# A change to a kernel

A Trainium2 kernel in raw Bass. Each change is traced through the code before it is run; then its result is given, and at the end why.

## The inputs

From the reference program:

~~~python
kernel_name = 'mk_conv_seq_d4_conv_nchw128_a60b3b'
~~~

The reference program's inputs, by name, type and shape:

~~~text
x: float32 [16, 128, 56, 56]
L0_conv_pos_w: float32 [128, 1, 3, 3]
L0_conv_pos_b: float32 [128]
L0_conv_ln1_g: float32 [128]
L0_conv_ln1_b: float32 [128]
L0_conv_qkv_w: float32 [128, 384]
L0_conv_qkv_b: float32 [384]
L0_conv_lepe_w: float32 [128, 1, 5, 5]
L0_conv_lepe_b: float32 [128]
L0_conv_wo_w: float32 [128, 128]
L0_conv_wo_b: float32 [128]
L0_conv_ln2_g: float32 [128]
L0_conv_ln2_b: float32 [128]
L0_conv_mlp_w1: float32 [128, 384]
L0_conv_mlp_b1: float32 [384]
L0_conv_mlp_w2: float32 [384, 128]
L0_conv_mlp_b2: float32 [128]
L1_conv_w_tm: float32 [4, 128, 3, 3]
L1_conv_b_tm: float32 [4]
L1_conv_w_tr: float32 [2, 128, 3, 3]
L1_conv_b_tr: float32 [2]
L1_conv_w_dcn: float32 [128, 128, 3, 3]
L1_conv_gn_gamma: float32 [128]
L1_conv_gn_beta: float32 [128]
L2_conv_w1: float32 [2, 8, 16, 16]
L2_conv_b1: float32 [2, 8, 16]
L2_conv_w2: float32 [2, 8, 16, 16]
L2_conv_b2: float32 [2, 8, 16]
L3_conv_w1: float32 [128, 1, 3, 3]
L3_conv_b1: float32 [128]
L3_conv_p1: float32 [128, 128, 1, 1]
L3_conv_pb1: float32 [128]
L3_conv_w2: float32 [128, 1, 3, 3]
L3_conv_b2: float32 [128]
L3_conv_p2: float32 [128, 128, 1, 1]
L3_conv_pb2: float32 [128]
~~~

## The kernel

This version passes the check below. Parts that the changes do not touch are left out, as marked.

~~~python
from contextlib import ExitStack, contextmanager
import concourse.bass as bass
from concourse import mybir
F32 = mybir.dt.float32
BF16 = mybir.dt.bfloat16
I32 = mybir.dt.int32
I16 = mybir.dt.int16
U32 = mybir.dt.uint32
ALU = mybir.AluOpType
ACT = mybir.ActivationFunctionType
AX = mybir.AxisListType
C = 128
# ... lines 13 to 16 left out
NCK = H // CH_ROWS
# ... lines 18 to 22 left out
def at(i):
    return START + i
# ... lines 25 to 35 left out
GROUPS = 3
# ... lines 37 to 47 left out
def sample_phase(nc, B, x_img, tables, d, out_img, peak_d):
    with ExitStack() as ctx:
# ... lines 50 to 71 left out
        smp = sb("smp", [TP, GROUPS, 3, C])
# ... lines 73 to 101 left out
        S = {n: sem(n) for n in names}
# ... lines 103 to 122 left out
        group = lambda b, t, g: (b * TILES + t) * GROUPS + g
# ... lines 124 to 147 left out
        def ring(q, j, t, g):
            n = (j * TILES + t) * GROUPS + g
            return n % NG, q * (2 * TILES * GROUPS // NG) + n // NG
# ... lines 151 to 205 left out
        def _(pool):
# ... lines 207 to 210 left out
            def period(p, q, j, tiles, table, fold):
                if tiles:
# ... lines 213 to 215 left out
                    for t in range(TILES):
                        rows = slice(0, rows_in(t))
                        for g in range(GROUPS):
# ... lines 219 to 226 left out
        def _(dve):
# ... lines 228 to 272 left out
            def lerp(p, q, j, t, g):
# ... lines 274 to 277 left out
                dve.wait_ge(S["turned"], at(n - GROUPS + 1))
# ... lines 279 to 309 left out
            def norm(f, j, k):
                px = slice(k * PIECE, (k + 1) * PIECE)
                dve.wait_ge(s_xin[k % 2], 32 * f + 16 * (k // 2) + 16)
                dve.sem_inc(S["issue"], 1)
                dve.scalar_tensor_tensor(out=img[:, j, px], in0=img[:, j, px], scalar=stat[:, 7:8], in1=xin[:, k % 2], op0=ALU.mult, op1=ALU.add).then_inc(S["gn"], 1)
# ... lines 315 to 350 left out
            def period(p, q, j, tiles, table, fold):
                f, o = p - 1, 1 - j
                for t in range(TILES):
# ... lines 354 to 378 left out
                    if fold and NORM_SLOT <= t < NORM_SLOT + 2:
                        for k in range(2):
                            norm(f, o, 2 * (t - NORM_SLOT) + k)
# ... lines 382 to 587 left out
                n = KXG[m][1] * H
                act.wait_ge(S["l1"], at(MX * f + m + 1))
                act.wait_ge(S["l2"], at(MX * f + m))
                act.activation(hid[:, 0, 0:n], p_fold[0][:, 0:n], ACT.Relu, bias=V["b1r"])
                act.activation(hid[:, 1, 0:n], p_fold[1][:, 0:n], ACT.Relu, bias=V["b1i"]).then_inc(S["relu1"], 1)
            def mix_value(f, p, m, table):
                n = KXG[m][1] * H
                if table:
                    act.wait_ge(S["offs"], at(p + 2))
                act.wait_ge(S["l2"], at(MX * f + m + 1))
                act.wait_ge(S["im"], at(MX * f + m))
                act.activation(val[:, 0, 0:n], p_prod[0][:, 0:n], ACT.Identity, bias=V["b2r"])
                act.activation(val[:, 1, 0:n], p_prod[1][:, 0:n], ACT.Identity, bias=V["b2i"]).then_inc(S["val"], 1)
            def store(f, j):
                act.wait_ge(S["prodc"], at(GR * (f + 1)))
                act.dma_start(out_img[bass.ds(f, 1)].rearrange("o c n -> (o c) n"), img[:, j, :]).then_inc(S["stored"], 16)
            def period(p, q, j, tiles, table, fold):
                f, o = p - 1, 1 - j
                for t in range(TILES):
                    if tiles:
                        copy_samples(p, j, t, 0)
                    if fold and MIX + 1 <= t < MIX + 1 + MX:
                        mix_value(f, p, t - MIX - 1, table)
                    if tiles:
                        copy_samples(p, j, t, 1)
                        copy_samples(p, j, t, 2)
                    if fold and t == 1:
                        root(f)
                    if table:
                        if t == 0:
                            pad(p + 1)
                        if ROWS_SLOT <= t < ROWS_SLOT + NCK:
                            copy_rows(p + 1, t - ROWS_SLOT)
                        for v in cells_at(t):
                            for u in range(2):
                                copy_cells(p + 1, 2 * v + u)
                    if fold and NORM_SLOT <= t < NORM_SLOT + 2:
                        for k in range(2):
                            positive(f, o, 2 * (t - NORM_SLOT) + k)
                    if fold:
                        for name, g in folds(t):
                            copy_turned(f, name, g)
                    if fold and MIX <= t < MIX + MX:
                        mix_relu(f, t - MIX)
                    if fold and t == END_SLOT:
                        store(f, o)
                    if tiles and t % CHUNK == CHUNK - 1:
                        result(p, j, t // CHUNK, CHUNK * TP, fold)
                    elif tiles and t == TILES - 1:
                        result(p, j, t // CHUNK, LAST, fold)
            pad(0)
            for c in range(NCK):
                copy_rows(0, c)
            for u in range(CELLS):
                copy_cells(0, u)
            over_periods(act, period)
            act.wait_ge(S["peak"], at(B))
            act.wait_ge(S["stored"], 16 * B + START)
            act.dma_start(peak_d, peak[:, 0:1]).then_inc(S["stored"], 16)
            act.wait_ge(S["stored"], 16 * B + 16 + START)
def pixel_bases():
    import numpy as np
    n = np.minimum(np.arange(TILES * TP), HW - 1).reshape(TILES, TP).T
    return np.stack([n // W + 1, n % W + 1], 2).astype(np.float32)
WIN = 8
NWIN = H // WIN
NW = NWIN * NWIN
WPX = WIN * WIN
HEADS = 4
HD = C // HEADS
TOPK = 4
DVE_TAPS = 16
LAST_TAPS = 10
DVE_TAPS3 = 4
# ... lines 662 to 667 stand in the diff
        sb = lambda name, shape, dt=F32: ctx.enter_context(nc.sbuf_tensor("at_" + name, shape, dt))
        ps = lambda name, shape, dt=F32: ctx.enter_context(nc.psum_tensor("at_" + name, shape, dt))
        sem = lambda name: ctx.enter_context(cleared_semaphore(nc, "at_" + name))
        ident = sb("ident", [C, C])
        mean_of = sb("mean_of", [C, C])
        vec = sb("vec", [C, len(VEC0)])
        taps3 = sb("taps3", [C, 9])
        taps5 = sb("taps5", [C, 25])
        diag3 = sb("diag3", [C, 9, C])
        diag5 = sb("diag5", [C, 25, C])
        wqkv = sb("wqkv", [C, 3 * C])
        wo = sb("wo", [C, C])
        w1 = sb("w1", [C, HID * C])
        w2 = sb("w2", [C, HID, C])
        eps = sb("eps", [C, 1])
        flat = sb("flat", [C, HW])
        padded = sb("padded", [C, HP, HP])
        x1 = sb("x1", [C, HW])
        dev = sb("dev", [C, HW])
        y = sb("y", [C, NW, WPX])
        kv = sb("kv", [C, NW, 2, WPX])
        vpad = sb("vpad", [C, H + 4, W + 4])
        oimg = sb("oimg", [C, HW])
        sq = sb("sq", [C, 2, CPX])
        ysum = sb("ysum", [C, NW])
        qm = sb("qm", [C, NW])
        km = sb("km", [C, NW])
        logit = sb("logit", [NW, NW])
        top = sb("top", [NW, 8])
        top_at = sb("top_at", [NW, 8], U32)
        chosen = sb("chosen", [1, NW * TOPK], U32)
        qz = sb("qz", [C, 2, NWIN, HEADS, WPX])
        qb = sb("qb", [C, 1])
        kvsel = sb("kvsel", [C, 2, 2, TOPK, WPX])
        prob = sb("prob", [C, 2, 2, TOPK * WPX])
        probT = sb("probT", [C, 2, 4, C])
        vT = sb("vT", [C, 2, 2, C])
        nmax = sb("nmax", [C, 2, 2])
        tot = sb("tot", [C, 2, 2])
        inv = sb("inv", [C, 2, 2])
        hid = sb("hid", [C, 2, HID, CPX])
        bank = [ps(f"bank{k}", [C, 512]) for k in range(8)]
        names = ("const zero log log2 posed tapped diag load padfree pad conv x1 mean dev sq var std rn y kv kcopy vcopy vpad ysum qkm qkmc logit lcopy "
                 "top topidx issue sel issue_pe q qz s vt vtc nb exp rec pn pt ptc pv oc lepe lepe2 qb wo x2 mean2 dev2 sq2 var2 std2 rn2 z "
                 "m1 gelu m2 fin stored chosen").split()
        S = {n: sem(n) for n in names}
        block = ctx.enter_context(nc.Block())
        def buf(odd, v):
            return (odd + v) % 2
        def each_row(engine, row):
            row(0, 0, True, False)
            with engine.Fori(0, (NWIN - 3) // 2) as j:
                row(2 * j + 1, 1, False, False)
                row(2 * j + 2, 0, False, False)
            row(NWIN - 2, 1, False, False)
            row(NWIN - 1, 0, False, True)
        def share(total, v):
            return total * v // NWIN
        def std1(c):
# ... lines 727 to 733 stand in the diff
            return {0: 0, 1: 1, 2: 0, 3: 0}.get(c, c - 2)
        def ck(c):
            return slice(c * CPX, (c + 1) * CPX)
        V = {n: vec[:, k:k + 1] for k, n in enumerate(VEC0)}
        @block.sync
        def _(sp):
            for dst, src in ((ident, w["ident"]), (mean_of, w["mean_of"]), (vec, w["vec0"]), (taps3, w["taps3"]), (taps5, w["taps5"]),
                             (wqkv, w["wqkv"]), (wo, w["wo"]), (w1, w["w1"]), (w2, w["w2"])):
                sp.dma_start(dst[:], src).then_inc(S["const"], 16)
            def load(b):
                sp.dma_start(flat[:], x_d[bass.ds(b, 1)].rearrange("o c n -> (o c) n")).then_inc(S["load"], 16)
            load(0)
            def serve(b, more):
                if more:
                    sp.wait_ge(S["padfree"], at(b + 1))
                    load(b + 1)
                sp.wait_ge(S["topidx"], at(b + 1))
                sp.dma_start(chosen[:].rearrange("o (w k) -> o w k", k=TOPK), top_at[:, 0:TOPK]).then_inc(S["chosen"], 16)
                sp.wait_ge(S["fin"], at(NCK * (b + 1)))
                sp.dma_start(out_img[bass.ds(b, 1)].rearrange("o c n -> (o c) n"), oimg[:]).then_inc(S["stored"], 16)
            with sp.Fori(0, B - 1) as b:
                serve(b, True)
            serve(B - 1, False)
            sp.wait_ge(S["stored"], 16 * B + START)
        @block.gpsimd
        def _(pool):
            pool.memset(vpad[:], 0.0).then_inc(S["zero"], 1)
            pool.memset(padded[:], 0.0).then_inc(S["zero"], 1)
            pool.memset(qz[:], 0.0).then_inc(S["zero"], 1)
            pool.memset(eps[:], LN_EPS).then_inc(S["zero"], 1)
            pool.sem_inc(S["sel"], START)
            pool.sem_inc(S["stored"], START)
            with pool.Fori(0, B) as b:
                pool.wait_ge(S["chosen"], 16 * b + 16)
                pool.wait_ge(S["vcopy"], at(NCK * (b + 1)))
                pool.sem_inc(S["issue"], 1)
                def row(r, odd, first, last):
                    for v in range(NWIN):
                        n = b * NW + r * NWIN + v
                        pool.wait_ge(S["vt"], at(n - 1))
                        pool.sem_inc(S["issue"], 1)
                        for k in range(TOPK):
                            src = pool.value_load(chosen[0:1, bass.ds(r * (NWIN * TOPK) + (v * TOPK + k), 1)], min_val=0, max_val=NW - 1)
                            copy = pool.tensor_copy(kvsel[:, buf(odd, v), :, k, :], kv[:, bass.ds(src, 1), :, :].rearrange("c o t p -> c (o t) p"))
                        copy.then_inc(S["sel"], 1)
                each_row(pool, row)
        @block.tensor
        def _(pe):
            for n in ("conv mean var kv qkm logit q s vt pt pv lepe lepe2 wo mean2 var2 m1 m2".split()):
                pe.sem_inc(S[n], START)
            pe.wait_ge(S["diag"], 34)
            pe.wait_ge(S["const"], 144)
            def conv(b, c):
                if c >= 2:
                    pe.wait_ge(S["x1"], at(NCK * b + c - 1))
                for k in range(DVE_TAPS3, 9):
                    last = pe.matmul(bank[c % 2][:, 0:CPX], diag3[:, k, :],
                                     padded[:, WIN * c + k // 3:WIN * c + k // 3 + WIN, k % 3:k % 3 + W], start=(k == DVE_TAPS3), stop=(k == 8))
                last.then_inc(S["conv"], 1)
            def mean(b, c):
                pe.wait_ge(S["x1"], at(NCK * b + c + 1))
                if c >= 2:
                    pe.wait_ge(S["dev"], at(NCK * b + c - 1))
                pe.matmul(bank[2 + c % 2][:, 0:CPX], mean_of[:], x1[:, ck(c)], start=True, stop=True).then_inc(S["mean"], 1)
            def var(b, c):
                pe.wait_ge(S["sq"], at(NCK * b + c + 1))
                if c >= 2:
                    pe.wait_ge(S["log"], at(NCK * b + c - 1))
                pe.matmul(bank[4 + c % 2][:, 0:CPX], mean_of[:], sq[:, c % 2, :], start=True, stop=True).then_inc(S["var"], 1)
            def keys_values(b, c):
                pe.wait_ge(S["y"], at(NCK * b + c + 1))
                if kv_before(c):
                    pe.wait_ge(S["vcopy"], at(NCK * b + kv_before(c)))
                    pe.wait_ge(S["vpad"], at(NCK * b + kv_before(c)))
# ... lines 808 to 810 left out
                last.then_inc(S["kv"], 1)
            def choose(b):
                pe.wait_ge(S["ysum"], at(NCK * (b + 1)))
                pe.wait_ge(S["vpad"], at(NCK * (b + 1)))
                for t in range(2):
                    last = pe.matmul(bank[t][:, 0:NW], wqkv[:, t * C:(t + 1) * C], ysum[:], start=True, stop=True)
                last.then_inc(S["qkm"], 1)
                pe.wait_ge(S["qkmc"], at(2 * b + 2))
                pe.matmul(bank[2][0:NW, 0:NW], qm[:], km[:], start=True, stop=True).then_inc(S["logit"], 1)
            def queries(b, r):
                pe.wait_ge(S["qz"], at(2 * (NCK * b + r)))
                pe.matmul(bank[0][:, 0:CPX], wqkv[:, 0:C], y[:, bass.ds(r * NWIN, NWIN), :], start=True, stop=True).then_inc(S["q"], 1)
            def scores(n, i, odd, v):
                pe.wait_ge(S["sel"], at(n + 1))
                pe.wait_ge(S["exp"], at(n - 1))
                for g in range(2):
                    last = pe.matmul(bank[1 + i][:, g * 256:(g + 1) * 256], qz[:, odd, v, 2 * g:2 * g + 2, :].rearrange("c h p -> c (h p)"),
                                     kvsel[:, i, 0, :, :].rearrange("c k p -> c (k p)"), start=True, stop=True)
                last.then_inc(S["s"], 1)
            def turn_values(n, i):
                pe.wait_ge(S["vtc"], at(n))
                for g in range(2):
                    last = pe.transpose(bank[3][:, g * C:(g + 1) * C],
                                        kvsel[:, i, 1, 2 * g:2 * g + 2, :].rearrange("c k p -> c (k p)"), ident[:])
                last.then_inc(S["vt"], 1)
            def turn_probs(n, i):
                pe.wait_ge(S["pn"], at(n + 1))
                pe.wait_ge(S["ptc"], at(n - 1))
                for kh in range(2):
                    for g in range(2):
                        last = pe.transpose(bank[4 + i][:, (2 * kh + g) * C:(2 * kh + g + 1) * C],
                                            prob[:, i, g, kh * C:(kh + 1) * C], ident[:])
                last.then_inc(S["pt"], 1)
            def weigh_values(n, i):
                pe.wait_ge(S["ptc"], at(n + 1))
                pe.wait_ge(S["vtc"], at(n + 1))
                pe.wait_ge(S["oc"], at(n))
                pe.sem_inc(S["issue_pe"], 1)
                for h in range(HEADS):
                    p = slice(HD * h, HD * (h + 1))
                    for kh in range(2):
                        last = pe.matmul(bank[6][p, 0:WPX], vT[:, i, kh, p], probT[:, i, 2 * kh + h // 2, h % 2 * WPX:(h % 2 + 1) * WPX],
                                         start=(kh == 0), stop=(kh == 1))
                last.then_inc(S["pv"], 1)
            def lepe(b, r, taps, first=False):
                for k in taps:
                    if k == DVE_TAPS and not first:
                        pe.wait_ge(S["tapped"], at(DVE_TAPS * (NCK * b + r - 1) + 1))
                    mm = pe.matmul(bank[7][:, 0:CPX], diag5[:, k, :], vpad[:, bass.ds(r * WIN + k // 5, WIN), k % 5:k % 5 + W],
                                   start=(k == DVE_TAPS), stop=(k == 24))
                    if k == 24:
                        mm.then_inc(S["lepe"], 1)
            def lepe_last(b, taps):
                for k in taps:
                    if k == LAST_TAPS:
                        pe.wait_ge(S["tapped"], at(DVE_TAPS * (NCK * (b + 1) - 1) + 1))
                    mm = pe.matmul(bank[7][:, 0:CPX], diag5[:, k, :], vpad[:, (NCK - 1) * WIN + k // 5:NCK * WIN + k // 5, k % 5:k % 5 + W],
                                   start=(k == LAST_TAPS), stop=(k == DVE_TAPS - 1))
                    if k == DVE_TAPS - 1:
                        mm.then_inc(S["lepe2"], 1)
            def out_proj(b, c):
                if c >= 2:
                    pe.wait_ge(S["x2"], at(NCK * b + c - 1))
                pe.matmul(bank[c % 2][:, 0:CPX], wo[:], oimg[:, ck(c)], start=True, stop=True).then_inc(S["wo"], 1)
            def mean2(b, c):
                pe.wait_ge(S["x2"], at(NCK * b + c + 1))
                if c >= 1:
                    pe.wait_ge(S["dev2"], at(NCK * b + c))
                pe.matmul(bank[2][:, 0:CPX], mean_of[:], dev[:, ck(c)], start=True, stop=True).then_inc(S["mean2"], 1)
            def var2(b, c):
                pe.wait_ge(S["sq2"], at(NCK * b + c + 1))
                if c >= 2:
                    pe.wait_ge(S["log2"], at(NCK * b + c - 1))
                pe.matmul(bank[3 + c % 2][:, 0:CPX], mean_of[:], sq[:, c % 2, :], start=True, stop=True).then_inc(S["var2"], 1)
            z = y[:].rearrange("c w p -> c (w p)")
            def mlp_in(b, c):
                pe.wait_ge(S["z"], at(NCK * b + c + 1))
                if c >= 1:
                    pe.wait_ge(S["gelu"], at(NCK * b + c))
                for j in range(HID):
                    last = pe.matmul(bank[4 + j][:, 0:CPX], w1[:, j * C:(j + 1) * C], z[:, ck(c)], start=True, stop=True)
                last.then_inc(S["m1"], 1)
            def mlp_out(b, c):
                pe.wait_ge(S["gelu"], at(NCK * b + c + 1))
                if c >= 2:
                    pe.wait_ge(S["fin"], at(NCK * b + c - 1))
                for j in range(HID):
                    last = pe.matmul(bank[7 if c % 2 else 3][:, 0:CPX], w2[:, j, :], hid[:, c % 2, j, :], start=(j == 0), stop=(j == HID - 1))
                last.then_inc(S["m2"], 1)
            with pe.Fori(0, B) as b:
                pe.wait_ge(S["pad"], b + 1)
                for c in range(NCK + 2):
                    if c < NCK:
                        conv(b, c)
                    if c == 1:
                        pe.wait_ge(S["fin"], at(NCK * b))
                    if 1 <= c <= NCK:
                        mean(b, c - 1)
                    if c >= 2:
                        var(b, c - 2)
                    if c >= NCK - 1:
                        keys_values(b, c - (NCK - 1))
                for c in range(3, NCK):
                    keys_values(b, c)
                choose(b)
                pe.wait_ge(S["vcopy"], at(NCK * (b + 1)))
                pe.wait_ge(S["vpad"], at(NCK * (b + 1)))
                pe.sem_inc(S["issue"], 1)
                queries(b, 0)
                lepe(b, 0, range(DVE_TAPS, 25), first=True)
                pe.wait_ge(S["qz"], at(2 * NCK * b + 2))
                def row(r, odd, first, last):
                    for v in range(NWIN):
                        n = b * NW + r * NWIN + v
                        if v == 0 and not first:
                            pe.wait_ge(S["qz"], at(2 * (NCK * b + r + 1)))
                        scores(n, buf(odd, v), odd, v)
                        if not first or v >= 2:
                            weigh_values(n - 2, buf(odd, v))
                        turn_values(n, buf(odd, v))
                        if not first or v >= 1:
                            turn_probs(n - 1, buf(odd, v + 1))
                        if last and 1 <= v < NWIN - 1:
                            more = DVE_TAPS - LAST_TAPS
                            lepe_last(b, range(LAST_TAPS + more * (v - 1) // (NWIN - 2), LAST_TAPS + more * v // (NWIN - 2)))
                        if not last:
                            if v >= 1:
                                pe_taps = 25 - DVE_TAPS
                                lepe(b, r + 1, range(DVE_TAPS + pe_taps * (v - 1) // (NWIN - 1), DVE_TAPS + pe_taps * v // (NWIN - 1)))
                            if v == 3:
                                queries(b, r + 1)
                each_row(pe, row)
                n = NW * b + NW
                weigh_values(n - 2, 1)
                turn_probs(n - 1, 0)
                weigh_values(n - 1, 0)
                pe.wait_ge(S["oc"], at(NW * (b + 1)))
                for c in range(NCK + 2):
                    if c < NCK:
                        out_proj(b, c)
                    if 1 <= c <= NCK:
                        mean2(b, c - 1)
                    if c >= 2:
                        var2(b, c - 2)
                for c in range(NCK + 1):
                    if c < NCK:
                        mlp_in(b, c)
                    if c >= 1:
                        mlp_out(b, c - 1)
        @block.vector
        def _(dve):
            for n in ("posed tapped x1 dev rn y vpad ysum qkmc lcopy top topidx nb rec pn oc x2 dev2 rn2 z fin".split()):
                dve.sem_inc(S[n], START)
            dve.wait_ge(S["const"], 144)
            for k in range(9):
# ... lines 966 to 986 left out
            def norm(b, c):
                i = NCK * b + c + 1
                dve.wait_ge(S["std"], at(i))
                dve.tensor_tensor(dev[:, ck(c)], dev[:, ck(c)], std1(c), ALU.mult).then_inc(S["rn"], 1)
                dve.wait_ge(S["rn"], at(i))
                dve.tensor_scalar(y[:, NWIN * c:NWIN * (c + 1), :].rearrange("c v (r q) -> c v r q", q=WIN),
                                  dev[:, ck(c)].rearrange("c (r v q) -> c v r q", r=WIN, v=NWIN),
                                  V["ln1_g"], V["ln1_b"], ALU.mult, ALU.add).then_inc(S["y"], 1)
                dve.wait_ge(S["y"], at(i))
                dve.tensor_reduce(ysum[:, NWIN * c:NWIN * (c + 1)], y[:, NWIN * c:NWIN * (c + 1), :], AX.X, ALU.add).then_inc(S["ysum"], 1)
            def image_values(b, c):
                dve.wait_ge(S["vcopy"], at(NCK * b + c + 1))
                dve.tensor_scalar(vpad[:, WIN * c + 2:WIN * (c + 1) + 2, 2:W + 2].rearrange("c r (v q) -> c v r q", q=WIN),
                                  kv_bank(c, 1)[:, 0:CPX].rearrange("c (v r q) -> c v r q", r=WIN, q=WIN), V["v_b"], None, ALU.add).then_inc(S["vpad"], 1)
            def choose(b):
                dve.wait_ge(S["qkm"], at(b + 1))
                dve.tensor_scalar(qm[:], bank[0][:, 0:NW], 1.0 / WPX, V["q_b"], ALU.mult, ALU.add).then_inc(S["qkmc"], 1)
                dve.tensor_scalar(km[:], bank[1][:, 0:NW], 1.0 / WPX, V["k_b"], ALU.mult, ALU.add).then_inc(S["qkmc"], 1)
                dve.wait_ge(S["logit"], at(b + 1))
                dve.tensor_scalar(logit[:], bank[2][0:NW, 0:NW], QSCALE, None, ALU.mult).then_inc(S["lcopy"], 1)
                dve.wait_ge(S["lcopy"], at(b + 1))
                dve.sem_inc(S["issue"], 1)
                dve.max(top[:], logit[:]).then_inc(S["top"], 1)
                dve.wait_ge(S["top"], at(b + 1))
                dve.sem_inc(S["issue"], 1)
                dve.max_index(top_at[:], top[:], logit[:]).then_inc(S["topidx"], 1)
            def score_max(n, i):
                dve.wait_ge(S["s"], at(n + 1))
                dve.wait_ge(S["exp"], at(n - 1))
                dve.tensor_reduce(nmax[:, i, :], bank[1 + i][:].rearrange("c (g k) -> c g k", g=2), AX.X, ALU.max,
                                  negate=True).then_inc(S["nb"], 1)
            def normalise(n, i):
                dve.wait_ge(S["exp"], at(n + 1))
                dve.reciprocal(inv[:, i, :], tot[:, i, :]).then_inc(S["rec"], 1)
                dve.wait_ge(S["rec"], at(n + 1))
                for g in range(2):
                    last = dve.tensor_scalar(prob[:, i, g, :], prob[:, i, g, :], inv[:, i, g:g + 1], None, ALU.mult)
                last.then_inc(S["pn"], 1)
            def sums(r):
                return oimg[:, bass.ds(r * CPX, CPX)].rearrange("c (r w) -> c r w", w=W)
            def outputs(n, r, v, tapped):
                dve.wait_ge(S["pv"], at(n + 1))
                dve.wait_ge(S["tapped"], at(tapped))
                here = sums(r)[:, :, WIN * v:WIN * (v + 1)]
                dve.scalar_tensor_tensor(out=here, in0=bank[6][:, 0:WPX].rearrange("c (r q) -> c r q", q=WIN), scalar=V["lepe_b"],
                                         in1=here, op0=ALU.add, op1=ALU.add).then_inc(S["oc"], 1)
            def tap(b, r, k, v):
                if k == 0:
                    dve.wait_ge(S["lepe"], at(NCK * b + r + 1))
                else:
                    dve.wait_ge(S["tapped"], at(DVE_TAPS * (NCK * b + r) + k))
                    if v >= 2:
                        dve.wait_ge(S["oc"], at(NW * b + NWIN * r + v - 1))
                start = bank[7][:, 0:CPX].rearrange("c (r w) -> c r w", w=W) if k == 0 else sums(r)
                dve.scalar_tensor_tensor(out=sums(r), in0=vpad[:, bass.ds(r * WIN + k // 5, WIN), k % 5:k % 5 + W],
                                         scalar=taps5[:, k:k + 1], in1=start, op0=ALU.mult, op1=ALU.add).then_inc(S["tapped"], 1)
            def rest_of_taps(b, r):
                dve.wait_ge(S["lepe2"], at(b + 1))
                dve.wait_ge(S["tapped"], at(DVE_TAPS * (NCK * b + r) + LAST_TAPS))
                dve.wait_ge(S["oc"], at(NW * b + NWIN * r + NWIN - 2))
                dve.tensor_tensor(sums(r), sums(r), bank[7][:, 0:CPX].rearrange("c (r w) -> c r w", w=W), ALU.add)\
                   .then_inc(S["tapped"], DVE_TAPS - LAST_TAPS)
            def residual2(b, c):
                dve.wait_ge(S["wo"], at(NCK * b + c + 1))
                dve.scalar_tensor_tensor(out=dev[:, ck(c)], in0=bank[c % 2][:, 0:CPX], scalar=V["wo_b"], in1=x1[:, ck(c)],
                                         op0=ALU.add, op1=ALU.add).then_inc(S["x2"], 1)
            def deviation2(b, c):
                dve.wait_ge(S["mean2"], at(NCK * b + c + 1))
                dve.tensor_tensor(z[:, ck(c)], dev[:, ck(c)], bank[2][:, 0:CPX], ALU.subtract).then_inc(S["dev2"], 1)
            def norm2(b, c):
                i = NCK * b + c + 1
                dve.wait_ge(S["std2"], at(i))
                dve.tensor_tensor(z[:, ck(c)], z[:, ck(c)], std2(c), ALU.mult).then_inc(S["rn2"], 1)
                dve.wait_ge(S["rn2"], at(i))
                dve.tensor_scalar(z[:, ck(c)], z[:, ck(c)], V["ln2_g"], V["ln2_b"], ALU.mult, ALU.add).then_inc(S["z"], 1)
            def finish(b, c):
                dve.wait_ge(S["m2"], at(NCK * b + c + 1))
                dve.scalar_tensor_tensor(out=oimg[:, ck(c)], in0=bank[7 if c % 2 else 3][:, 0:CPX], scalar=V["mlp_b2"], in1=dev[:, ck(c)],
                                         op0=ALU.add, op1=ALU.add).then_inc(S["fin"], 1)
# ... lines 1066 to 1079 stand in the diff
                image_values(b, 1)
                for c in range(4, NCK):
                    norm(b, c)
                    image_values(b, c - 2)
                image_values(b, NCK - 2)
                image_values(b, NCK - 1)
                choose(b)
                dve.wait_ge(S["stored"], 16 * b + START)
                dve.sem_inc(S["issue"], 1)
                def row(r, odd, first, last):
                    for v in range(NWIN):
                        n = b * NW + r * NWIN + v
                        score_max(n, buf(odd, v))
                        taps = LAST_TAPS if last else DVE_TAPS
                        done, end = share(taps, v), share(taps, v + 1)
                        if v >= 2:
                            outputs(n - 2, r, v - 2, DVE_TAPS * (NCK * b + r) + done)
                        elif not first:
                            outputs(n - 2, r - 1, v - 2 + NWIN, DVE_TAPS * (NCK * b + r))
                        tap(b, r, done, v)
                        normalise(n, buf(odd, v))
                        for k in range(done + 1, end):
                            tap(b, r, k, v)
                    if last:
                        rest_of_taps(b, r)
                each_row(dve, row)
                for v in (NWIN - 2, NWIN - 1):
                    outputs(NW * b + NW - NWIN + v, NWIN - 1, v, DVE_TAPS * NCK * (b + 1))
                for c in range(NCK + 1):
                    if c < NCK:
# ... lines 1110 to 1116 stand in the diff
        @block.scalar
        def _(act):
            for n in ("sq std log log2 kcopy vcopy qz vtc exp ptc sq2 std2 gelu padfree".split()):
                act.sem_inc(S[n], START)
            act.wait_ge(S["zero"], 4)
            act.wait_ge(S["qb"], 1)
            act.wait_ge(S["const"], 144)
            z = y[:].rearrange("c w p -> c (w p)")
            def square(b, c):
                act.wait_ge(S["dev"], at(NCK * b + c + 1))
                if c >= 2:
                    act.wait_ge(S["var"], at(NCK * b + c - 1))
                act.activation(sq[:, c % 2, :], dev[:, ck(c)], ACT.Square).then_inc(S["sq"], 1)
            def log_var(b, c):
                act.wait_ge(S["var"], at(NCK * b + c + 1))
                act.activation(std1(c), bank[4 + c % 2][:, 0:CPX], ACT.Ln, bias=eps[:]).then_inc(S["log"], 1)
            def deviate(b, c):
                act.wait_ge(S["log"], at(NCK * b + c + 1))
                act.activation(std1(c), std1(c), ACT.Exp, scale=-0.5).then_inc(S["std"], 1)
            def copy_kv(b, c):
                act.wait_ge(S["kv"], at(NCK * b + c + 1))
                for t, s, bias in ((0, "kcopy", "k_b"), (1, "vcopy", "v_b")):
                    act.activation(kv[:, NWIN * c:NWIN * (c + 1), t, :], kv_bank(c, t)[:, 0:CPX].rearrange("c (v p) -> c v p", p=WPX),
                                   ACT.Identity, bias=V[bias]).then_inc(S[s], 1)
            def queries(b, r, heads, odd, first=False):
                act.wait_ge(S["q"], at(NCK * b + r + 1))
                act.wait_ge(S["s"], at(NW * b) if first else at(NW * b + NWIN * (r - 1)))
                for h in heads:
                    p = slice(HD * h, HD * (h + 1))
                    last = act.activation(qz[p, odd, :, h, :], bank[0][p, 0:CPX].rearrange("c (v p) -> c v p", p=WPX),
                                          ACT.Identity, bias=qb[p, :], scale=QSCALE)
                last.then_inc(S["qz"], 1)
            def exponent(n, i):
                act.wait_ge(S["nb"], at(n + 1))
                act.wait_ge(S["pt"], at(n - 1))
                for g in range(2):
                    last = act.activation(prob[:, i, g, :], bank[1 + i][:, g * 256:(g + 1) * 256], ACT.Exp,
                                          bias=nmax[:, i, g:g + 1], accum_out=tot[:, i, g:g + 1])
                last.then_inc(S["exp"], 1)
            def turned_values(n, i):
                act.wait_ge(S["vt"], at(n + 1))
                act.wait_ge(S["pv"], at(n - 1))
                act.activation(vT[:, i].rearrange("c g p -> c (g p)"), bank[3][:, 0:2 * C], ACT.Copy).then_inc(S["vtc"], 1)
            def copy_probs(n, i):
                act.wait_ge(S["pt"], at(n + 1))
                act.wait_ge(S["pv"], at(n - 1))
                act.activation(probT[:, i].rearrange("c g p -> c (g p)"), bank[4 + i][:], ACT.Copy).then_inc(S["ptc"], 1)
            def square2(b, c):
                act.wait_ge(S["dev2"], at(NCK * b + c + 1))
                if c >= 2:
                    act.wait_ge(S["var2"], at(NCK * b + c - 1))
                act.activation(sq[:, c % 2, :], z[:, ck(c)], ACT.Square).then_inc(S["sq2"], 1)
            def log_var2(b, c):
                act.wait_ge(S["var2"], at(NCK * b + c + 1))
                act.activation(std2(c), bank[3 + c % 2][:, 0:CPX], ACT.Ln, bias=eps[:]).then_inc(S["log2"], 1)
            def deviate2(b, c):
                act.wait_ge(S["log2"], at(NCK * b + c + 1))
                act.activation(std2(c), std2(c), ACT.Exp, scale=-0.5).then_inc(S["std2"], 1)
            def gelu(b, c):
                act.wait_ge(S["m1"], at(NCK * b + c + 1))
                if c >= 2:
                    act.wait_ge(S["m2"], at(NCK * b + c - 1))
                for j in range(HID):
                    last = act.activation(hid[:, c % 2, j, :], bank[4 + j][:, 0:CPX], ACT.Gelu, bias=V[f"mlp_b1_{j}"])
                last.then_inc(S["gelu"], 1)
            def pad(b):
                act.wait_ge(S["load"], 16 * b + 16)
                act.activation(padded[:, 1:H + 1, 1:W + 1], flat[:].rearrange("c (h w) -> c h w", w=W), ACT.Copy).then_inc(S["pad"], 1)
# ... lines 1185 to 1202 stand in the diff
                queries(b, 0, range(2, 4), 0, first=True)
                def row(r, odd, first, last):
                    for v in range(NWIN):
                        n = b * NW + r * NWIN + v
                        if not first or v >= 1:
                            copy_probs(n - 1, buf(odd, v + 1))
                        exponent(n, buf(odd, v))
                        turned_values(n, buf(odd, v))
                        if not last and v in (4, 5):
                            queries(b, r + 1, range(2 * v - 8, 2 * v - 6), 1 - odd)
                each_row(act, row)
                copy_probs(NW * b + NW - 1, 0)
                if more:
                    act.wait_ge(S["x1"], at(NCK * (b + 1)))
                    pad(b + 1)
                for c in range(1, NCK + 2):
                    if c <= NCK:
# ... lines 1220 to 1227 stand in the diff
            with act.Fori(0, B - 1) as b:
                image(b, True)
            image(B - 1, False)
VEC0 = ["pos_b", "ln1_g", "ln1_b", "q_b", "k_b", "v_b", "lepe_b", "wo_b", "ln2_g", "ln2_b", "mlp_b2", "mlp_b1_0", "mlp_b1_1", "mlp_b1_2"]
VEC2 = ["gamma", "beta", "b1r", "b1i", "b2r", "b2i"]
def transform_matrices():
    import numpy as np
    n = np.arange(W)
    root = np.sqrt(float(W))
    fw = np.zeros((2, W, KX, 2, 2))
    ang = 2 * np.pi * np.outer(n, np.arange(KX)) / W
    for r in range(2):
        fw[r, :, :, r, 0] = np.cos(ang) / root
        fw[r, :, :, r, 1] = -np.sin(ang) / root
    ang = 2 * np.pi * np.outer(n, n) / H
    co, si = np.cos(ang) / root, np.sin(ang) / root
    fh = np.zeros((H, 2, 2, H))
    fh[:, 0, 0], fh[:, 0, 1], fh[:, 1, 0], fh[:, 1, 1] = co, -si, si, co
    ih = np.zeros((2, H, H, 2))
    ih[0, :, :, 0], ih[0, :, :, 1], ih[1, :, :, 0], ih[1, :, :, 1] = co, si, -si, co
    iw = np.zeros((2, KX, 2, 2, W))
    ang = 2 * np.pi * np.outer(np.arange(KX), n) / W
    weight = np.full((KX, 1), 2.0)
    weight[0] = weight[-1] = 1.0
    sine = np.sin(ang)
    sine[0] = sine[-1] = 0.0
    for r in range(2):
        iw[r, :, 0, r] = weight * np.cos(ang) / root
        iw[r, :, 1, r] = -weight * sine / root
    f = lambda a, r, c: np.ascontiguousarray(a.reshape(r, c).astype(np.float32))
    return {"dft_fw": f(fw, 2 * W, 4 * KX), "dft_fh": f(fh, 2 * H, 2 * H), "dft_ih": f(ih, 2 * H, 2 * H), "dft_iw": f(iw, 4 * KX, 2 * W)}
Q8, Q4 = 127.0, 7.0
VEC3 = ["b1", "pb1", "b2", "pb2"]
def quantised_phase(nc, B, x_img, peak_d, w, out_img):
    with ExitStack() as ctx:
        sb = lambda name, shape, dt=F32: ctx.enter_context(nc.sbuf_tensor("qu_" + name, shape, dt))
        ps = lambda name, shape, dt=F32: ctx.enter_context(nc.psum_tensor("qu_" + name, shape, dt))
        ident = sb("ident", [C, C])
        vec = sb("vec", [C, len(VEC3)])
        V = {n: vec[:, k:k + 1] for k, n in enumerate(VEC3)}
        raw = {"w1": sb("raw_w1", [C, 9]), "p1": sb("raw_p1", [C, C]), "w2": sb("raw_w2", [C, 9]), "p2": sb("raw_p2", [C, C])}
        whole = {n: sb("whole_" + n, list(a.shape)) for n, a in raw.items()}
        point = {n: sb("point_" + n, [C, C], BF16) for n in ("p1", "p2")}
        diag = {n: sb("diag_" + n, [C, 9, C], BF16) for n in ("w1", "w2")}
        peaks = sb("peaks", [C, 5])
        tops = sb("tops", [C, 5])
        scale = sb("scale", [C, 5])
        inv = sb("inv", [C, 5])
        hi = sb("hi", [C, 2])
        lo = sb("lo", [C, 2])
        few = sb("few", [C, 16])
        held = sb("held", [C, B * HW], I16)
        held_q = held[:].bitcast(BF16)
        xin = sb("xin", [C, 2, HW])
        real = sb("real", [C, 2, HW])
        padded = sb("padded", [C, 2, HP, HP], BF16)
        quant = sb("quant", [C, 2, HW], BF16)
        relued = sb("relued", [C, 4, CPX])
        chunk_hi = sb("chunk_hi", [C, NCK])
        bank = [ps(f"bank{k}", [C, 512]) for k in range(8)]
        ck = lambda c: slice(c * CPX, (c + 1) * CPX)
        back4 = lambda c: {0: 3, 1: 3, 2: 3, 3: NCK}.get(c, 4)
        img = lambda b: bass.ds(b * HW, HW)
        rows = lambda a: a.rearrange("c (h w) -> c h w", w=W)
        def one_ahead(eng, start, finish):
            start(0, 0)
            if B > 2:
                with eng.Fori(0, B // 2 - 1) as pair:
                    start(pair, 1)
                    finish(pair, 0)
                    start(pair + 1, 0)
                    finish(pair, 1)
            start(B // 2 - 1, 1)
            finish(B // 2 - 1, 0)
# ... lines 1302 to 1638 left out
~~~

## The check

Each version is built for the chip and then run in the instruction-level simulator with its race detector on. The run must end, and the outputs must be finite and agree with the reference within bounds. A version can fail by a data race, a semaphore race, a deadlock, NaN or inf, wrong values, a read of memory that it has not written, or a refusal by the build. The simulator fills memory that was never written with NaN and refuses most reads of bytes that still belong to an earlier tile.

## Change 1, to the kernel above

~~~diff
--- before.py
+++ after.py
@@ -662,6 +662,7 @@
 HID = 3
 LN_EPS = 1e-6
 QSCALE = float(C) ** -0.5
+LOG_AND_EXP = "natural_log_exp_and_others"
 def attention_phase(nc, B, x_d, w, out_img):
     with ExitStack() as ctx:
         ctx.callback(nc.all_engine_barrier)
@@ -727,7 +728,6 @@
             return kv[:].rearrange("c w t p -> c (w t p)")[:, 2 * CPX * c:2 * CPX * c + CPX]
         def std2(c):
             return x1[:, ck(c)]
-        GROUPS = ((0, 4), (4, NCK))
         def kv_bank(c, t):
             return bank[(6, 6, 0, 2)[c if c < 4 else 1 + (c - 4) % 3] + t]
         def kv_before(c):
@@ -1066,14 +1066,12 @@
             with dve.Fori(0, B) as b:
                 dve.wait_ge(S["pad"], b + 1)
                 for c in range(NCK + 1):
-                    if c == NCK - 1:
-                        norm(b, 0)
-                    if c == NCK:
-                        norm(b, 1)
                     if c < NCK:
                         residual(b, c)
                     if c >= 1:
                         deviation(b, c - 1)
+                    if c >= NCK - 1:
+                        norm(b, c - NCK + 1)
                 image_values(b, 0)
                 norm(b, 2)
                 norm(b, 3)
@@ -1110,7 +1108,9 @@
                         residual2(b, c)
                     if c >= 1:
                         deviation2(b, c - 1)
-                for c in range(NCK):
+                    if c >= 4:
+                        norm2(b, c - 4)
+                for c in range(NCK - 3, NCK):
                     norm2(b, c)
                 for c in range(NCK):
                     finish(b, c)
@@ -1185,18 +1185,17 @@
                 act.wait_ge(S["pad"], b + 1)
                 act.sem_inc(S["padfree"], 1)
             def image(b, more):
+                act.preload_act_table_set(LOG_AND_EXP)
                 for c in range(1, NCK + 2):
                     if c <= NCK:
                         square(b, c - 1)
                     if c >= 2:
                         log_var(b, c - 2)
-                    if c - 1 == GROUPS[0][1]:
-                        for k in range(*GROUPS[0]):
-                            deviate(b, k)
+                    if c >= 3:
+                        deviate(b, c - 3)
                     if c >= NCK:
                         copy_kv(b, c - NCK)
-                for k in range(*GROUPS[1]):
-                    deviate(b, k)
+                deviate(b, NCK - 1)
                 for c in range(2, NCK):
                     copy_kv(b, c)
                 queries(b, 0, range(0, 2), 0, first=True)
@@ -1220,8 +1219,9 @@
                         square2(b, c - 1)
                     if c >= 2:
                         log_var2(b, c - 2)
-                for c in range(NCK):
-                    deviate2(b, c)
+                    if c >= 3:
+                        deviate2(b, c - 3)
+                deviate2(b, NCK - 1)
                 for c in range(NCK):
                     gelu(b, c)
             pad(0)
~~~

### Trace

**Step 1. The hunks.**
- H1: adds the constant string `LOG_AND_EXP`.
- H2: removes the attention phase's local `GROUPS`.
- H3 (vector): `norm(b, 0)` and `norm(b, 1)` move after `residual`/`deviation` of their trip. Touches dev, y, ysum, kv (as std1); std, rn, y, ysum.
- H4 (vector): `norm2(b, c - 4)` moves into the residual2/deviation2 loop, with the last three after it. Touches z, x1; std2, rn2, z.
- H5 (scalar): adds a table preload, and `deviate(b, c - 3)` moves inside the loop. Touches kv (as std1); std.
- H6 (scalar): `deviate2(b, c - 3)` moves inside the loop. Touches x1 (as std2); std2.

**Step 2. Sizes.** The definitions of H and W are left out. `each_row` covers row 0, pairs from `(NWIN - 3) // 2`, then NWIN-2 and NWIN-1, so NWIN is odd. With CPX = 8·W in a bank of 512, and `v in (4, 5)` used, NWIN = NCK = 7 and CPX = 448 fit.

**Step 3. Names.** Is `GROUPS` still read in the attention phase? Its printed uses were the test `if c - 1 == GROUPS[0][1]` and the two `range(*GROUPS[...])` loops, all removed. The module-level `GROUPS = 3` serves `sample_phase`. No reader is left behind.

**Step 4. Preload.** Ln and Exp are both in `natural_log_exp_and_others`, as the Trainium skill's page "ScalarE: Activation LUTs" says. Later Gelu needs another set, and loads are placed before activations that need one. The skill does not describe the preload builder call, so its acceptance stays a small unknown.

**Step 5. First loop, scalar side.** c runs 1..8. c=3: square(2), log_var(1), deviate(0). c=5: square(4), log_var(3), deviate(2). c=7: square(6), log_var(5), deviate(4), copy_kv(0). c=8: log_var(6), deviate(5), copy_kv(1). Then deviate(6). Each chunk occurs once and in order, so std counts 1..7 keep their meaning. `act.wait_ge(S["log"], at(NCK * b + c + 1))` guards the in-place Exp.

**Step 6. Does copy_kv overwrite a live std1?** std1(c) is kv flat [896c, 896c+448), and copy_kv(c) writes [896c, 896c+896). copy_kv waits kv ≥ c+1, the matmul waits y ≥ c+1, and y follows `dve.wait_ge(S["rn"], at(i))`, whose increment comes from the reader of std1(c). Ordered.

**Step 7. First loop, vector side, for a cycle.** c=6: residual(6), deviation(5), norm(0). c=7: deviation(6), norm(1). norm(0) needs std 1, given at scalar c=3. Tensor c=6 ends in keys_values(0), needing y 1. All of norm(0)'s inputs were issued earlier: conv(6) and mean(5) precede it in that trip. Tensor c=7 has keys_values(1) needing vcopy 1 and vpad 1. copy_kv(0) follows log_var(5), which needs var 6, issued before keys_values(1). image_values(0) follows norm(1), whose std 2 exists. norm(6) needs std 7, after copy_kv(1) on scalar, needing kv 2 only. No cycle. The body of residual is left out.

**Step 8. Banks in the first part, with std now early.** Do key/value matmuls hit a bank still being read? keys_values(2) uses banks 0,1 and keys_values(3) banks 2,3. Before keys_values(3), tensor has passed var(6), which waits sq 7, which waits dev 7. Means are therefore consumed. For keys_values(2), mean(6) has already waited x1 7. Banks 4,5 are next written by turn_probs, long after copy_kv on the scalar queue. These hold.

**Step 9. Second loop, counts.** Vector trips 0..7: norm2(0..3) at c=4..7, then norm2(4..6). Scalar trips 1..8: deviate2(0..5) at c=3..8, then deviate2(6). Each chunk once. norm2(0) at vector c=4 needs std2 1. Scalar c=3 needs dev2 3 and var2 2, both available by tensor c=3. norm2(2) at c=6 needs scalar c=5, that is dev2 5 and var2 4, also available. No cycle.

**Step 10. In-place data.** norm2(0) rewrites z chunk 0. Its other reader, square2(0), comes before std2 1 through var2 and log2. x1 chunk 0 is read by residual2(0) before x2 1, and written by log_var2(0) after it. Both are ordered.

**Step 11. What did the old order of std2 guard?** Formerly all deviate2 calls came after log_var2(6) on scalar, so std2 ≥ 1 implied every variance bank had been read. norm2(0) passed this to z 1, and `mlp_in(b, 0)` waits only `pe.wait_ge(S["z"], at(NCK * b + c + 1))`, since `if c >= 1` skips the gelu wait. Now z 1 implies only deviate2(0), at scalar c=3. Which bank does mlp_in(0) write? `bank[4 + j]` gives banks 4, 5, 6. var2 writes `bank[3 + c % 2]`: chunk 5 is in bank 4, chunk 6 in bank 3.

**Step 12. Does another wait cover log_var2(5), the last reader of bank 4?** For image 0, relative counts:
- var2(6) waits sq2 ≥ 7 and log2 ≥ 5. log2 5 covers chunks 0..4; log_var2(5) would make it 6.
- sq2 7 comes from square2(6), the first instruction of scalar c=7. log_var2(5) stands after it.
- mean2(6) waits x2 7 and dev2 6; vector then has passed at most norm2(1), thus std2 2, from scalar c=4.
- mlp_in(0) waits z 1, from vector c=4.

No edge runs from log_var2(5)'s read of `bank[4][:, 0:CPX]` to mlp_in(0)'s write of the same 448 columns. If NCK were even, chunk NCK-1 would be in bank 4 and equally unguarded.

**Step 13. Could timing hide it?** var2(6) lies between sq2 7 and mlp_in(0), and may outlast log_var2(5). That is duration, not order. The Trainium skill's PSUM page asks for semaphore guards by bank × quadrant; here tensor writes and scalar reads the same bank and partitions.

**Step 14. Neighbouring accesses.** mlp_out(0) writes bank 3 after gelu 1, which follows log_var2(6) on scalar, so bank 3 is safe. mlp_in(1) waits gelu 1 and is safe too. Bank 5 and 6 were last read in the attention rows, before the `oc` wait and the scalar work above.

**Step 15. Weighing.** Counts, cycles and data in SBUF close. One unordered pair remains: log_var2(5) reading bank 4 against mlp_in(0) writing it, in every image. The missing edge does not depend on schedule, so the race detector is expected to report it. The remaining doubt is whether it judges by order or by actual overlap, plus the preload call. The forecast is a data race on PSUM bank 4.

Verdict before the run: it fails with a data race (chance of passing: 10 in 100).

### Result

The version failed with a data race.

~~~text
PsumBankConflict: PSUM bank conflict (core 0): PE WRITE(at_bank4) and the earlier Activation READ(at_bank4) both use PSUM bank 4, partitions 0-31, and nothing orders them: the earlier instruction is Activation instruction #278 and engine PE is only synchronized with Activation instructions through #277.
Prior Instruction I-6692 : ACT Activation wait:S[at_var2]>=R[Activation_tmp_6077] out=[dt.float32@at_x1_set+2240:[[3136, 128], [1, 448]]] in=[dt.float32@at_bank4_set:[[512, 128], [1, 448]], dt.float32@at_eps_set:[[1, 128], [1, 1]], 1, 0] func=ActivationFunctionType.Ln  update:S[at_log2]++1
Current Instruction I-4374 :  PE Matmult wait:S[at_z]>=R[PE_tmp_2908] out=[dt.float32@at_bank4_set:[[512, 128], [1, 448]]] in=[dt.float32@at_y_set:[[3136, 128], [1, 448]], dt.float32@at_w1_set:[[384, 128], [1, 128]]] start_tensor_calc=True stop_tensor_calc=True tile_size=(128, 128) tile_position=(0, 0) 
~~~

## Trying a fix

Step 12 already found this fault. The message's PE matmul waiting on `at_z` is `mlp_in(b, 0)`, writing `bank[4]`; Activation #278, with `Ln` and the `at_log2` update, writes `at_x1_set+2240` = 5·448, so it is `log_var2(b, 5)`. PE knows only #277; `mlp_in(b, 0)` must also wait for `log2`.

~~~diff
--- before.py
+++ after.py
@@ -886,4 +886,6 @@
             def mlp_in(b, c):
                 pe.wait_ge(S["z"], at(NCK * b + c + 1))
+                if c == 0:
+                    pe.wait_ge(S["log2"], at(NCK * (b + 1)))
                 if c >= 1:
                     pe.wait_ge(S["gelu"], at(NCK * b + c))
~~~

The wait for all NCK `log2` counts puts every variance read before the first write of banks 4, 5 and 6; later chunks inherit it through tensor order. It cannot deadlock: `log_var2(b, 6)` needs `var2(b, 6)`, issued earlier on tensor, and scalar reaches it before any `gelu`. The next `log2` increments come from the same engine, ordered after those counted. The message already shows that the preload builds. A second hidden race is the remaining, small risk. Chance of passing: 92 in 100.

The patched version passed the check.

The pass confirms that the added `log2` wait cures the race with the change kept; the patched version was not run on a chip. Count NCK asks for one more read than bank 4 needs: six counts cover chunk 5, and chunk 6 reads bank 3. That gives up a possible overlap of `mlp_in(b, 0)` with `log_var2(b, 6)`. The moved hunks were not tested one by one.

## Why change 1 failed

Where one engine reads a PSUM bank, another may write the same bank on the same 32-partition quadrant only if an order stands between the two; the message names bank 4, partitions 0-31, and says that nothing orders the pair. Before the change every `deviate2` stood after `log_var2(6)`, so std2, and through it z, carried all the variance reads to PE. The Trainium skill's PSUM page says that the hardware does not arbitrate an overlap: it raises `PSUM_COLLISION`, and reads can return wrong data. A chip is exposed whenever the two overlap in time; not run.

The trace in hindsight. The forecast was right. Steps 11 and 12 decided it and hold. The passing run of the patched version bears this out, since one wait on `log2` was enough. Step 15's doubt about order or overlap is settled by "nothing orders them". Step 4's doubt about the preload call is settled as far as the build and the check: the patched version passed with it. Step 7 left the body of `residual` unseen, and step 2 inferred NWIN = 7, which `[3136, 128]` and `[1, 448]` support.

To carry over. When per-chunk work moves from after a loop into it, list which earlier reads its semaphore used to imply. Then check every later writer of those PSUM banks, above all a first trip that skips its own bank wait.
